# A change to a kernel

A Trainium2 kernel in Tile. Each change is traced through the code before it is run; then its result is given, and at the end why.

## The inputs

The reference program's inputs, by name, type and shape:

~~~text
x: float32 [32, 128, 128]
ctx_1024: float32 [32, 128, 128]
mask_1x1xSxS2_if1: int32 [1, 1, 128, 128]
L0_attn_w_qkv: float32 [384, 128]
L0_attn_w_out: float32 [128, 128]
L0_xattn_Wq: float32 [128, 128]
L0_xattn_bq: float32 [128]
L0_xattn_Wk: float32 [128, 128]
L0_xattn_bk: float32 [128]
L0_xattn_Wv: float32 [128, 128]
L0_xattn_bv: float32 [128]
L0_xattn_Wo: float32 [128, 128]
L0_xattn_bo: float32 [128]
L0_ffn_Wq: float32 [128, 128]
L0_ffn_Wk: float32 [128, 128]
L0_ffn_Wv: float32 [128, 128]
L0_ffn_Wo: float32 [128, 128]
L0_ffn_Wff: float32 [128, 128]
L1_attn_w_qkv: float32 [128, 384]
L1_xattn_Wq: float32 [128, 128]
L1_xattn_bq: float32 [128]
L1_xattn_Wk: float32 [128, 128]
L1_xattn_bk: float32 [128]
L1_xattn_Wv: float32 [128, 128]
L1_xattn_bv: float32 [128]
L1_xattn_Wo: float32 [128, 128]
L1_xattn_bo: float32 [128]
L1_ffn_W_up: float32 [64, 1024]
L1_ffn_A_up: float32 [64, 64, 32]
L1_ffn_B_up: float32 [64, 64, 32]
L1_ffn_scale_up: float32 [1]
L1_ffn_bias_up: float32 [4096]
L1_ffn_W_down: float32 [64, 4096]
L1_ffn_A_down: float32 [64, 32, 64]
L1_ffn_B_down: float32 [64, 32, 64]
L1_ffn_scale_down: float32 [1]
L1_ffn_bias_down: float32 [1024]
L2_attn_w_in: float32 [384, 128]
L2_attn_b_in: float32 [384]
L2_attn_conv_w: float32 [384, 3]
L2_attn_conv_b: float32 [384]
L2_attn_w1: float32 [64, 33]
L2_attn_b1: float32 [64]
L2_attn_w2: float32 [256, 64]
L2_attn_b2: float32 [256]
L2_attn_filt_bias: float32 [2, 128]
L2_attn_filt_decay: float32 [2, 128]
L2_attn_w_out: float32 [128, 128]
L2_attn_b_out: float32 [128]
L2_xattn_W_q: float32 [128, 128]
L2_xattn_b_q: float32 [128]
L2_xattn_W_k: float32 [128, 128]
L2_xattn_b_k: float32 [128]
L2_xattn_W_v: float32 [128, 128]
L2_xattn_b_v: float32 [128]
L2_xattn_W_out: float32 [128, 128]
L2_xattn_b_out: float32 [128]
L2_ffn_W1: float32 [512, 128]
L2_ffn_b1: float32 [512]
L2_ffn_W2: float32 [128, 512]
L2_ffn_b2: float32 [128]
L2_ffn_scale: float32 []
L3_attn_Wq: float32 [128, 1024]
L3_attn_Wk: float32 [128, 1024]
L3_attn_Wv: float32 [128, 1024]
L3_attn_W_pre_th: float32 [16, 16]
L3_attn_W_post_th: float32 [16, 16]
L3_attn_mem_k: float32 [16, 4, 64]
L3_attn_mem_v: float32 [16, 4, 64]
L3_attn_head_scale_params: float32 [1, 16, 1, 1]
L3_attn_Wg: float32 [128, 1024]
L3_attn_bg: float32 [1024]
L3_attn_Wo: float32 [1024, 128]
L3_xattn_wq: float32 [128, 128]
L3_xattn_bq: float32 [128]
L3_xattn_wk: float32 [128, 128]
L3_xattn_bk: float32 [128]
L3_xattn_wv: float32 [128, 128]
L3_xattn_bv: float32 [128]
L3_ffn_Wqkv: float32 [6, 128, 3072]
L3_ffn_q_scale: float32 [6, 64]
L3_ffn_k_scale: float32 [6, 64]
L3_ffn_Wo: float32 [6, 1024, 128]
L3_ffn_ln_g: float32 [6, 128]
L3_ffn_ln_b: float32 [6, 128]
L3_ffn_W1: float32 [6, 128, 682]
L3_ffn_b1: float32 [6, 682]
L3_ffn_W2: float32 [6, 341, 128]
L3_ffn_b2: float32 [6, 128]
~~~

## The kernel

This version passes the check below. Parts that the changes do not touch are left out, as marked.

~~~python
import math
from contextlib import ExitStack
import ml_dtypes
import numpy as np
import concourse.bacc as bacc
import concourse.bass as bass
import concourse.tile as tile
from concourse import mybir
from concourse.bass_utils import run_bass_kernel_spmd
from concourse.masks import make_identity
F32 = mybir.dt.float32
BF16 = mybir.dt.bfloat16
# ... lines 13 to 20 left out
S = 128
# ... lines 22 to 92 left out
def _constants():
# ... lines 94 to 123 left out
    band = np.where((k > q) | (q > k + 32), f(-1.0e30), f(0.0))
    c["half"] = np.concatenate([np.tile(causal, (1, 4)), np.tile(band, (1, 4))], axis=1).astype(bf)
    a, ib, j = (p % 8)[:, None, None], np.arange(16)[None, :, None], np.arange(132)[None, None, :]
    c["mem"] = np.where(8 * ib + a < j - 4, f(FMASK), f(0.0)).reshape(128, 16 * 132)
    hide = np.full((128, 1360), -1.0e30, f)
    for ib in range(16):
        w = 32 * (ib // 4) + 36
        at = (0, 144, 416, 832)[ib // 4] + (ib % 4) * w
        hide[:, at:at + w] = np.where((8 * ib + p % 8)[:, None] < np.arange(w)[None] - 4, f(-1.0e30), f(0.0))
# ... lines 133 to 152 left out
    base = ((half + f(0.4 * 64)) / f(1.4 * 64)).astype(f)
    power = (t - 64) / f(16)
    sc = np.power(base[None, :], power[:, None]).astype(f)
    sc = np.concatenate([sc, sc], -1)
    sgn = np.where(np.arange(64) < 32, f(-1), f(1))
    cos, sin = np.cos(fr).astype(f), (np.sin(fr) * sgn).astype(f)
    c["rot"] = np.stack([np.stack([cos * sc, sin * sc], 1), np.stack([cos / sc, sin / sc], 1)], 1).astype(f)
# ... lines 160 to 167 left out
def _layout(i):
    mats, cols, rows = _mats(i), _cols(i), _rows(i)
    a = {
        "x": i["x"], "ctx": i["ctx_1024"],
        "mask": np.asarray(i["mask_1x1xSxS2_if1"]).reshape(128, 128),
        "mats": np.stack(list(mats.values()), axis=1),
        "cols": np.stack(list(cols.values()), axis=1),
        "rows": np.stack(list(rows.values()))[None],
# ... lines 176 to 222 left out
class General:
    def __init__(self, ctx, tc, i, out, names):
# ... lines 225 to 230 left out
        cp = self.cp = ctx.enter_context(tc.tile_pool(name="const", bufs=1))
        self.X = cp.tile([128, NB, 128], F32, name="X")
        self.load_x()
        def load(key, dt=F32, eng=None):
            src = i[key]
            t = cp.tile(list(src.shape), dt, name=key)
# ... lines 237 to 243 left out
        self.ident = cp.tile([128, 128], F32, name="ident")
        make_identity(nc, self.ident)
        self.identh = cp.tile([128, 2, 128], BF16, name="identh")
        nc.vector.tensor_copy(self.identh[:, 0, :], self.ident)
        nc.vector.tensor_scalar(self.identh[:, 1, :], self.ident, 80.0, None, ALU.mult)
        self.ones = cp.tile([1, 128], F32, name="ones")
        nc.vector.memset(self.ones, 1.0)
        self.eps = cp.tile([128, 1], F32, name="eps")
        nc.vector.memset(self.eps, EPS)
        self.mv = cp.tile([128, NB, 2], F32, name="mv")
        self.rstd = cp.tile([128, NB], F32, name="rstd")
# ... lines 255 to 299 left out
    def mm(self, out, lhsT, rhs, start=True, stop=True):
        self.nc.tensor.matmul(out, lhsT=lhsT, rhs=rhs, start=start, stop=stop)
# ... lines 302 to 337 left out
    def mha(self, pre, cross, scale, causal=False, mask=None, out=True):
        nc, tc = self.nc, self.tc
        ob = f"{pre}_bo" in self.row_at
        with ExitStack() as es:
# ... lines 342 to 354 left out
            for b4 in range(NB // 4):
# ... lines 356 to 385 left out
                for j in range(4):
# ... lines 387 to 389 left out
                    for hf in range(2):
                        sc = self.p2([128, 2, 512], "sc")
                        for u in range(2):
                            g = 32 * (2 * hf + u)
                            self.mm(sc[:, u, :], qT[g:g + 32, c], kTm[g:g + 32, j], stop=not causal)
                            if causal:
                                self.mm(sc[:, u, :], self.identh[:, 1, :], self.half[:, 0:512], start=False)
                        s8 = sc.rearrange("p u (r k) -> p (u r) k", r=4)
# ... lines 398 to 443 left out
    def l0_ffn(self):
        nc, tc = self.nc, self.tc
        scale = 128.0 ** -0.5
        with ExitStack() as es:
# ... lines 448 to 452 left out
            for b4 in range(NB // 4):
# ... lines 454 to 471 left out
                for j in range(4):
                    b = 4 * b4 + j
                    c = slice(128 * j, 128 * j + 128)
                    P = wk.tile([128, 16, 128], F32, tag="P", name="P")
                    for hf in range(2):
                        sc = self.p2([128, 2, 512], "sc")
                        for u in range(2):
                            g = 32 * (2 * hf + u)
                            self.mm(sc[:, u, :], kT[g:g + 32, c], qTm[g:g + 32, j])
                        s8 = sc.rearrange("p u (r k) -> p (u r) k", r=4)
                        mx = wk.tile([128, 8], F32, tag="mx", name="mx")
                        nc.vector.tensor_reduce(mx, s8, AX.X, ALU.max)
                        t = P[:, 8 * hf:8 * hf + 8, :]
# ... lines 485 to 487 left out
                    nc.vector.tensor_reduce(rs, P, AX.X, ALU.add)
# ... lines 489 to 492 left out
                    for h in range(16):
                        self.mm(av[:, h, :], P[:, h, :], vs[:, h, :])
# ... lines 495 to 935 left out
    def l3_attn_one(self, b, wk, w2, dr, raw, rn, x, aw, awo, abg, hide, mv, mix1, mix2, kT):
# ... lines 937 to 991 left out
        nc.vector.tensor_tensor(kept, kept, thr[:, :, 7:8].to_broadcast([128, 9, J]), ALU.is_ge)
# ... lines 993 to 1114 left out
    def band_one(self, b, wk, Z, x, raw, rn, va, wqkv, wo):
# ... lines 1116 to 1118 left out
        qkT = wk.tile([128, 16, 128], F32, tag="qkT", name="qkT")
        for u in range(4):
# ... lines 1121 to 1124 left out
            (nc.vector.tensor_copy if u % 2 else nc.scalar.copy)(qkT[:, 4 * u:4 * u + 4, :], p)
# ... lines 1126 to 1130 left out
        for f in range(2):
            sc = self.p2([128, 2, 4, 128], "sc")
            for e in range(2):
                self.mm(sc[:, e].rearrange("p c k -> p (c k)"), self.identh[:, 0, :], self.half[:, 512:1024],
                        stop=False)
            for c in range(4):
                for e in range(2):
                    r = slice(64 * e, 64 * e + 64)
                    self.mm(sc[:, e, c, :], qkT[r, 4 * f + c, :], qkT[r, 8 + 4 * f + c, :], start=False,
                            stop=c == 3)
            s8 = sc.rearrange("p e c k -> p (e c) k")
# ... lines 1142 to 1161 left out
        H = wk.tile([128, NB, 64], F32, tag="H", name="H", bufs=1)
        for b4 in range(NB // 4):
            p = self.p1([128, 4, 64])
            self.mm(p, self.bg("shift"), Z[:, 4 * b4:4 * b4 + 4, 64:128])
            nc.scalar.copy(H[:, 4 * b4:4 * b4 + 4, :], p)
            for j in range(4):
                b = 4 * b4 + j
                st = self.sp.tile([128, 2, 6], F32, tag="bnst2", name="bnst2")
                nc.vector.bn_stats(st[:, 0, :], Z[:, b, 0:64])
                nc.vector.bn_stats(st[:, 1, :], H[:, b, :])
                nc.vector.bn_aggr(self.mv[:, b, :], st)
        self.rstds()
        for b4 in range(NB // 4):
            xn = wk.tile([128, 4, 128], F32, tag="xn", name="xn")
            for j in range(4):
                b = 4 * b4 + j
                for src, o in ((Z[:, b, 0:64], 0), (H[:, b, :], 64)):
                    nc.vector.tensor_scalar(xn[:, j, o:o + 64], src, self.mv[:, b, 0:1], self.rstd[:, b:b + 1],
                                            ALU.subtract, ALU.mult)
            p = self.p1([128, 512])
            for j in range(4):
                nc.tensor.transpose(p[:, 128 * j:128 * j + 128], xn[:, j, :], self.ident)
            xT = wk.tile([128, 512], F32, tag="xT", name="xT")
            nc.scalar.activation(xT, p, AF.Identity, bias=self.col(f"L3f_b{l}"), scale=self.col(f"L3f_g{l}"))
            us = []
            for c in range(3):
                m = min(128, 341 - 128 * c)
                gp = self.p1([128, 512], "gp")
                self.mm(gp[0:m], w1[:, 341 + 128 * c:341 + 128 * c + m], xT)
                g = wk.tile([128, 512], F32, tag="g", name="g")
                nc.scalar.activation(g[0:m], gp[0:m], AF.Gelu, bias=self.col(f"L3f_b1{l}1{c}")[0:m])
                ap = self.p1([128, 512], "ap")
                self.mm(ap[0:m], w1[:, 128 * c:128 * c + m], xT)
                u = wk.tile([128, 512], F32, tag=f"u{c}", name=f"u{c}")
                nc.vector.scalar_tensor_tensor(u[0:m], ap[0:m], self.col(f"L3f_b1{l}0{c}")[0:m], g[0:m],
                                               ALU.add, ALU.mult)
                us.append((u, m))
            y = self.p1([128, 4, 128], "y")
            for j in range(4):
                for c, (u, m) in enumerate(us):
                    self.mm(y[:, j, :], u[0:m, 128 * j:128 * j + 128], w2[0:m, c, :], start=c == 0, stop=False)
                self.mm(y[:, j, :], self.ones, self.row(f"L3f_b2{l}"), start=False)
            z = Z[:, 4 * b4:4 * b4 + 4, :]
            nc.vector.tensor_tensor(z, z, y, ALU.add)
            if l == DEPTH - 1:
                x = self.X[:, 4 * b4:4 * b4 + 4, :]
                nc.gpsimd.tensor_tensor(x, x, z, ALU.add)
class Lane:
    def __init__(self, engine, tc):
        self.engine, self.tc, self.last = engine, tc, None
    def __getattr__(self, name):
        call = getattr(self.engine, name)
        def run(*a, **k):
            if name == "dma_start":
                return call(*a, **k)
            with self.tc.issue_after(self.last.ins) if self.last is not None else ExitStack():
                self.last = call(*a, **k)
            return self.last
        return run
class Ordered:
    def __init__(self, nc, tc):
        self.nc = nc
        for e in ("tensor", "vector", "scalar", "gpsimd"):
            setattr(self, e, Lane(getattr(nc, e), tc))
    def __getattr__(self, name):
        return getattr(self.nc, name)
class Fast(General):
    LOW, HIGH = 1.0e-20, 1.0e25
    general = False
    def __init__(self, *a):
        super().__init__(*a)
# ... lines 1233 to 1244 stand in the diff
            m = self.mat_at
            cuts = (0, m["L2a_in0"], m["L3x_q"], len(m))
            with self.tc.tile_pool(name="ctxT", bufs=1) as cx:
                self.some_mats(cx, *cuts[0:2])
                self.ctxT = cx.tile([128, NB * 128], F32, name="ctxT")
                with self.tc.tile_pool(name="small0", bufs=4) as self.sp:
                    self.stream((("L0a", "causal"), ("L0x", "cross"), ("L0f", "keys"), ("L1a", "plain"), ("L1x", "masked")),
                                context=True, fresh=True)
            dr = es0.enter_context(self.tc.tile_pool(name="L2ad", bufs=1, space=DRAM))
            self.flt = dr.tile([2, 128, 256], F32, name="flt")
            self.filters()
            with self.tc.tile_pool(name="small3", bufs=4) as self.sp:
                self.l1_ffn()
            with self.tc.tile_pool(name="ctxT1", bufs=1) as cx:
                self.some_mats(cx, *cuts[1:3])
                with self.tc.tile_pool(name="small5", bufs=4) as self.sp:
                    self.l2_attn()
                self.ctxT = cx.tile([128, NB * 128], F32, name="ctxT")
                with self.tc.tile_pool(name="small1", bufs=4) as self.sp:
                    self.stream((("L2x", "cross"),), context=True)
                with self.tc.tile_pool(name="small4", bufs=4) as self.sp:
                    self.l2_ffn()
            with ExitStack() as es:
                self.pools(es, "c")
                self.l3_attn()
            with self.tc.tile_pool(name="small2", bufs=4) as self.sp:
                self.l3_ffn()
    def look(self, recip):
        for f, op in enumerate((ALU.min, ALU.max)):
            self.nc.vector.tensor_reduce(self.cert[:, f, self.ncert:self.ncert + 1], recip, AX.XY, op)
        self.ncert += 1
    def verdict(self):
        nc = self.nc
        ext = self.cp.tile([128, 2], F32, name="ext")
        nc.vector.tensor_reduce(ext[:, 0:1], self.cert[:, 0, :], AX.X, ALU.min)
        nc.vector.tensor_reduce(ext[:, 1:2], self.cert[:, 1, :], AX.X, ALU.max)
        nc.vector.tensor_scalar(ext[:, 0:1], ext[:, 0:1], 1.0 / self.HIGH, None, ALU.is_ge)
        nc.vector.tensor_scalar(ext[:, 1:2], ext[:, 1:2], 1.0 / self.LOW, None, ALU.is_le)
        good = self.cp.tile([128, 1], F32, name="good")
        nc.vector.tensor_tensor(good, ext[:, 0:1], ext[:, 1:2], ALU.mult)
        onec = self.cp.tile([128, 1], F32, name="onec")
        nc.vector.memset(onec, 1.0)
        bad = self.cp.tile([1, 1], I32, name="bad")
        with self.tc.tile_pool(name="psv", bufs=1, space=PSUM) as ps:
            p = ps.tile([1, 1], F32, name="count")
            self.mm(p, good, onec)
            nc.vector.tensor_scalar(bad, p, 127.5, None, ALU.is_lt)
        return bad
    def prepared(self, wk, bank, pre, kind):
        nc = self.nc
        st = {"pre": pre, "kind": kind, "cross": kind in ("cross", "masked"), "out": kind != "plain"}
        if kind in ("causal", "masked"):
            drop = wk.tile([128, 4, 128], BF16, tag="drop", name="drop", bufs=1)
            if kind == "masked":
                mi = wk.tile([128, 128], I32, tag="mi", name="mi", bufs=1)
                nc.sync.dma_start(out=mi, in_=self.i["mask"])
                keep = wk.tile([128, 128], F32, tag="keep", name="keep", bufs=1)
                nc.vector.tensor_scalar(keep, mi, 0, None, ALU.not_equal)
                nc.vector.tensor_scalar(keep, keep, 1.0, 1.0e30, ALU.subtract, ALU.mult)
                p = bank([128, 128], "mp")
                nc.tensor.transpose(p, keep, self.ident)
                for r in range(4):
                    nc.vector.tensor_copy(drop[:, r, :], p)
            else:
                nc.gpsimd.memset(drop, 0.0)
                nc.gpsimd.affine_select(out=drop, in_=drop, pattern=[[0, 4], [1, 128]], compare_op=ALU.is_ge,
                                        fill=-1.0e30, base=0, channel_multiplier=-1)
            st["drop"] = drop.rearrange("p r q -> p (r q)")
        if st["cross"]:
            st["qb"] = qb = wk.tile([128, 4], F32, tag="qb", name="qb")
            nc.vector.tensor_scalar(qb, self.sm("m4"), self.col(f"{pre}_bq"), None, ALU.mult)
# ... lines 1316 to 1329 left out
    def stream(self, stages, context=False, fresh=False):
# ... lines 1331 to 1333 left out
        with ExitStack() as es:
            wk = es.enter_context(tc.tile_pool(name="st", bufs=2))
            one = es.enter_context(tc.tile_pool(name="st1", bufs=1))
            p2 = es.enter_context(tc.tile_pool(name="stp2", bufs=2, space=PSUM))
# ... lines 1338 to 1381 left out
            def queries(g):
# ... lines 1383 to 1421 left out
            def scores(n):
# ... lines 1423 to 1427 left out
                sc = [p2.tile([128, 2, 512], F32, tag="sc", name="sc") for _ in range(2)]
                if drop is not None:
                    for g in range(4):
                        self.mm(sc[g // 2][:, g % 2, :], self.identh[:, 0, :], drop, stop=False)
                for g in range(4):
                    r = slice(32 * g, 32 * g + 32)
                    self.mm(sc[g // 2][:, g % 2, :], s["kT"][r, c], s["qTm"][r, :, j, :], start=drop is None)
                for f in range(2):
                    nc.scalar.activation(PT[:, 8 * f:8 * f + 8, :].rearrange("p h q -> p (h q)"),
                                         sc[f].rearrange("p u k -> p (u k)"), AF.Exp, scale=scale)
# ... lines 1438 to 1451 left out
            def values(n):
# ... lines 1453 to 1505 left out
            def squares(s, y):
# ... lines 1507 to 1523 left out
            def closed(g):
                st, s = T[g // 8], G[g]
                if st["kind"] == "keys":
                    y = product(s, s["oT"], "L0f_o")
                    s["z"] = wk.tile([128, 4, 128], F32, tag="z", name="z")
                    squares(s, y)
# ... lines 1530 to 1550 left out
            def third(g):
                st, s = T[g // 8], G[g]
                if st["kind"] == "keys":
                    y = product(s, s["zT"], "L0f_ff")
                    s["z"] = wk.tile([128, 4, 128], F32, tag="z", name="z")
                    squares(s, y)
# ... lines 1557 to 1566 left out
            def context_group(g):
                t = wk.tile([128, 4, 128], F32, tag="ct", name="ct")
                nc.sync.dma_start(out=t, in_=self.i["ctx"][4 * g:4 * g + 4].rearrange("b s d -> s b d"))
                p = bank([128, 4, 128], "cp")
                for j in range(4):
                    nc.tensor.transpose(p[:, j, :], t[:, j, :], self.ident)
                nc.scalar.copy(self.ctxT[:, 512 * g:512 * g + 512], p.rearrange("p b s -> p (b s)"))
            after = ((last, 10), (units, 9), (third, 8), (second, 7), (units, 6), (closed, 5), (features, 4))
            ahead = ((turned, 5), (queries, 3), (keyed, 2), (valued, 1), (normed, 9))
            for t in range(-9, M + 11):
                n = t - 3
                if 0 <= n < M and n % 2 == 1:
                    outputs(n)
                for fn, at in after:
                    n = t - at
                    if n % 4 == 3 and 0 <= n < M:
                        fn(n // 4)
                if context and -3 <= t < NB - 3 and t % 4 == 1:
                    context_group((t + 3) // 4)
                for fn, at in ahead:
                    n = t + at
                    if n % 4 == 0 and 0 <= n < M:
                        if fn is normed and n % NB == 0:
                            T[n // NB] = self.prepared(wk, bank, *stages[n // NB])
                        fn(n // 4)
                if 0 <= t - 1 < M:
                    summed(t - 1)
                if 0 <= t < M:
                    scores(t)
                for n in (t - 2, t - 1):
                    if 0 <= n < M and (T[n // NB]["kind"] == "keys") == (n == t - 2):
                        values(n)
        self.nc = plain
    def guess(self, wk, v, name):
        nc = self.nc
        y = wk.tile([128, v.shape[-1]], F32, tag="ry" + name, name="ry")
        yi = y.bitcast(I32)
        nc.vector.tensor_scalar(yi, v.bitcast(I32), 1, None, ALU.logical_shift_right)
        nc.vector.tensor_scalar(yi, yi, -1.0, 1597463007.0, ALU.mult, ALU.add)
        return y
    def rsqrt(self, wk, v, name, eng=None, y=None):
        nc, n = self.nc, v.shape[-1]
        eng = eng or nc.vector
        y = self.guess(wk, v, name) if y is None else y
        t = wk.tile([128, n], F32, tag="rt" + name, name="rt")
        for _ in range(3):
            eng.tensor_tensor(t, y, y, ALU.mult)
            if eng is nc.gpsimd:
                eng.tensor_tensor(t, t, v, ALU.mult)
                eng.tensor_scalar(t, t, -0.5, 1.5, ALU.mult, ALU.add)
                eng.tensor_tensor(y, t, y, ALU.mult)
            else:
                eng.scalar_tensor_tensor(t, t, -0.5, v, ALU.mult, ALU.mult)
                eng.scalar_tensor_tensor(y, t, 1.5, y, ALU.add, ALU.mult)
        return y
    def l3_ffn(self):
        if self.general:
            return super().l3_ffn()
        tc, i, plain = self.tc, self.i, self.nc
        nc = self.nc = Ordered(plain, tc)
        N = DEPTH * NB
        with ExitStack() as es:
            one = es.enter_context(tc.tile_pool(name="L3f1", bufs=1))
            wt = es.enter_context(tc.tile_pool(name="L3fw", bufs=2))
            wk = es.enter_context(tc.tile_pool(name="L3f", bufs=2))
            p2 = es.enter_context(tc.tile_pool(name="L3fp2", bufs=3, space=PSUM))
            p1 = es.enter_context(tc.tile_pool(name="L3fp1", bufs=2, space=PSUM))
            def mm(out, lhsT, rhs, start=True, stop=True):
                nc.tensor.matmul(out, lhsT=lhsT, rhs=rhs, start=start, stop=stop)
            def turn(out, src):
                nc.tensor.transpose(out, src, self.ident)
            def bank(shape, name):
                return p1.tile(shape, F32, tag="b", name=name)
            def banks(shape, name):
# ... lines 1641 to 1646 stand in the diff
            uc = one.tile([128, 512], F32, name="uc")
            nc.gpsimd.memset(uc, 1.0)
            for j in range(2):
                nc.gpsimd.memset(zs2[j], 0.0)
                nc.gpsimd.memset(va2[j], 1.0)
            room = wt.tile([128, 6, 512], F32, tag="wqkv", name="room")
            ct, ctxT, xnT, qT, kT, PT = (room[:, k, :] for k in range(6))
            mats = wt.tile([128, 8, 128], F32, tag="wo", name="mats")
            nc.sync.dma_start(out=mats[:, 0:3, :], in_=i["mats"][:, self.mat_at["L3x_q"]:self.mat_at["L3x_q"] + 3, :])
            vx = wt.tile([128, 682], F32, tag="w1", name="vx")[:, 0:516].rearrange("p (j e) -> p j e", j=4)
            nc.gpsimd.memset(vx, 1.0)
            xrc = one.tile([128, NB, 1], F32, name="xrc")
            bv = bank([128, 128], "bv")
            mm(bv, self.ones, self.row("L3x_bv"))
            nc.scalar.copy(mats[:, 3, :], bv)
            R = {}
            def root(g, name):
                v = wk.tile([128, 4], F32, tag="fv", name="fv")
                nc.vector.tensor_scalar(v, self.mv[:, 4 * g:4 * g + 4, 1], EPS, None, ALU.add)
                rn = self.rsqrt(wk, v, name, nc.gpsimd)
                nb = wk.tile([128, 4], F32, tag="xnb", name="xnb")
                nc.gpsimd.tensor_tensor(nb, self.mv[:, 4 * g:4 * g + 4, 0], rn, ALU.mult)
                nc.gpsimd.tensor_scalar(nb, nb, -1.0, 0.0, ALU.mult, ALU.add)
                R[g] = rn, nb
            def normed(g):
                rn, nb = R[g]
                for j in range(4):
                    nc.scalar.activation(Z[:, 4 * g + j, :], self.X[:, 4 * g + j, :], AF.Identity, scale=rn[:, j:j + 1],
                                         bias=nb[:, j:j + 1])
            def x_root(g):
                nc.sync.dma_start(out=ct.rearrange("p (b d) -> p b d", b=4),
                                  in_=i["ctx"][4 * g:4 * g + 4].rearrange("b s d -> s b d"))
                root(g, "x")
            def x_norm(g):
                normed(g)
                x = self.X[:, 4 * g:4 * g + 4, :]
                nc.gpsimd.tensor_tensor(x, x, mats[:, 3, :].unsqueeze(1).to_broadcast([128, 4, 128]), ALU.add)
            def x_turn(g):
                for src, dst, eng in ((Z[:, 4 * g:4 * g + 4, :].rearrange("p b d -> p (b d)"), xnT, nc.vector.tensor_copy),
                                      (ct, ctxT, nc.scalar.copy)):
                    p = bank([128, 512], "xtp")
                    for j in range(4):
                        c = slice(128 * j, 128 * j + 128)
                        turn(p[:, c], src[:, c])
                    eng(dst, p)
            def x_keys(g):
                p = bank([128, 512], "xqp")
                mm(p, mats[:, 0, :], xnT)
                nc.scalar.activation(qT, p, AF.Identity, bias=self.col("L3x_bq"))
                p = bank([128, 512], "xkp")
                mm(p, mats[:, 1, :], ctxT)
                nc.vector.tensor_scalar(kT, p, self.col("L3x_bk"), None, ALU.add)
            def x_scores(g):
                p = bank([128, 4, 128], "xvp")
                for j in range(4):
                    mm(p[:, j, :], ctxT[:, 128 * j:128 * j + 128], mats[:, 2, :])
                nc.scalar.copy(vx[:, :, 0:128], p)
                p = bank([128, 512], "xsp")
                for j in range(4):
                    c = slice(128 * j, 128 * j + 128)
                    mm(p[:, c], kT[:, c], qT[:, c])
                nc.scalar.activation(PT, p, AF.Exp, scale=128.0 ** -0.5)
            def x_values(g):
                for j2 in range(2):
                    b = 4 * g + 2 * j2
                    p = bank([128, 2, 129], "xy")
                    for j in range(2):
                        k = 2 * j2 + j
                        mm(p[:, j, :], PT[:, 128 * k:128 * k + 128], vx[:, k, :])
                    nc.vector.reciprocal(xrc[:, b:b + 2, :], p[:, :, 128:129])
# ... lines 1717 to 1729 left out
                w1 = wt.tile([128, 682], F32, tag="w1", name="w1")
                nc.sync.dma_start(out=w1, in_=i["dw1"][l])
                w2 = wt.tile([128, 3, 128], F32, tag="w2", name="w2")
                nc.sync.dma_start(out=w2, in_=i["dw2"][l])
                dqs = wt.tile([1, 256], F32, tag="dqs", name="dqs", bufs=1)
                nc.sync.dma_start(out=dqs, in_=i["dqs"][:, 256 * l:256 * l + 256])
                p = bank([128, 256], "tabp")
                mm(p, self.ones, dqs)
                tab = wt.tile([128, 2, 2, 64], F32, tag="tab", name="tab")
                nc.vector.tensor_tensor(tab.rearrange("p w c d -> p (w c d)"), p, rot, ALU.mult)
                rs = wt.tile([128, NB, 16], F32, tag="rs", name="rs")
                W[l] = (wqkv, wo, w1, w2, tab, rs)
            def shifted(g):
                p = bank([128, 4, 128], "zT")
                for j in range(4):
                    turn(p[:, j, :], Z[:, 4 * (g % 8) + j, :])
                zs = zs2[g % 2]
                nc.scalar.copy(zs[0:64], p[0:64])
                nc.vector.tensor_copy(zs[64:128, :, 1:128], p[64:128, :, 0:127])
            def queries(n, w):
                x = zs2[n // 4 % 2][:, n % 4, :]
                if w == 0:
                    S[n] = {"raw": wk.tile([128, 32, 64], F32, tag="raw", name="raw", bufs=3),
                            "ss": wk.tile([128, 32], F32, tag="ss", name="ss")}
                pp = banks([128, 16, 64], "qk")
                for u in range(2):
                    c = 1024 * w + 512 * u
                    mm(pp[:, 8 * u:8 * u + 8, :], x, W[n // NB][0][:, c:c + 512])
                S[n]["qk"] = pp
            def squares(n):
                S[n]["sq"] = wk.tile([128, 16, 64], F32, tag="sq", name="sq", bufs=1)
                nc.scalar.activation(S[n]["sq"], S[n]["qk"], AF.Square)
            def back(a):
                return bass.AP(a.tensor, a.offset + 32, [list(a.ap[0]), [64, 1], [-32, 2], [1, 32]])
            def swapped(n, w):
                qk = S[n]["qk"]
                S[n]["t"] = t = wk.tile([128, 16, 2, 32], F32, tag="rt", name="rt")
                o = bass.AP(t.tensor, t.offset + 32, [list(t.ap[0]), [64, 16], [-32, 2], [1, 32]])
                nc.vector.tensor_tensor(o, qk.rearrange("p h (o d) -> p h o d", o=2), back(W[n // NB][4][:, w, 1, :])
                                        .to_broadcast([128, 16, 2, 32]), ALU.mult)
            def rotated(n, w):
                r = S[n]["raw"][:, 16 * w:16 * w + 16, :]
                nc.vector.tensor_tensor(r, S[n]["qk"], W[n // NB][4][:, w, 0, :].unsqueeze(1)
                                        .to_broadcast([128, 16, 64]), ALU.mult)
                nc.gpsimd.tensor_tensor(r, r, S[n]["t"].rearrange("p h o d -> p h (o d)"), ALU.add)
            def summed(n, w):
                nc.vector.tensor_reduce(S[n]["ss"][:, 16 * w:16 * w + 16], S[n]["sq"], AX.X, ALU.add)
            def scaled(n):
                s = S[n]
                v = wk.tile([128, 32], F32, tag="ssv", name="ssv")
                nc.vector.tensor_scalar(v, s["ss"], 1e-24, None, ALU.max)
                rn = self.rsqrt(wk, v, "s", nc.gpsimd)
                nc.gpsimd.tensor_tensor(s["raw"], s["raw"], rn.unsqueeze(2).to_broadcast([128, 32, 64]), ALU.mult)
            def turned(n, us):
                s = S[n]
                flat = s["raw"].rearrange("p h d -> p (h d)")
                if us[0] == 0:
                    s["qkT"] = wk.tile([128, 16, 128], F32, tag="qkT", name="qkT")
                for u in us:
                    p = bank([128, 4, 128], "rT")
                    for c in range(4):
                        o = 512 * u + 128 * c
                        turn(p[:, c, :], flat[:, o:o + 128])
                    (nc.vector.tensor_copy if u % 2 else nc.scalar.copy)(s["qkT"][:, 4 * u:4 * u + 4, :], p)
            def valued(n):
                vp = banks([128, 16, 64], "vp")
                for u in range(2):
                    mm(vp[:, 8 * u:8 * u + 8, :], zs2[n // 4 % 2][:, n % 4, :],
                       W[n // NB][0][:, 2048 + 512 * u:2560 + 512 * u])
                nc.scalar.copy(va2[n % 2][:, :, 0:64], vp)
            def scores(n):
# ... lines 1801 to 1815 stand in the diff
                    s["P"].append(P)
            def values(n):
                s = S[n]
                va, rs = va2[n % 2], W[n // NB][5]
                s["ao"] = ao = wk.tile([128, 2, 4, 2, 64], F32, tag="ao", name="ao", bufs=1)
                for f in range(2):
                    av = banks([128, 2, 512], "av")
                    a5 = av[:, :, 0:260].rearrange("p e (c d) -> p e c d", c=4)
                    for c in range(4):
                        for e in range(2):
                            for t in range(2):
                                q = slice(64 * t, 64 * t + 64)
                                mm(a5[q, e, c, :], s["P"][f][:, 4 * e + c, q], va[:, 8 * f + 2 * c + e, :])
                    r = rs[:, n % NB, 8 * f:8 * f + 8].rearrange("p (e c o) -> p e c o", e=2, o=1)
                    nc.vector.reciprocal(r, a5[:, :, :, 64:65])
                    nc.vector.tensor_tensor(ao[:, f].rearrange("p c e d -> p e c d"), a5[:, :, :, 0:64],
                                            r.to_broadcast([128, 2, 4, 64]), ALU.mult)
            def features(n):
                s = S[n]
                o = s["ao"].rearrange("p f c e d -> p (f c e d)")
                s["oT"] = oT = wk.tile([128, 8, 128], F32, tag="oT", name="oT", bufs=1)
                for u in range(2):
                    p = bank([128, 4, 128], "oTp")
                    for c in range(4):
                        k = 128 * (4 * u + c)
                        turn(p[:, c, :], o[:, k:k + 128])
                    nc.scalar.copy(oT[:, 4 * u:4 * u + 4, :], p)
            def projected(n):
                oT = S.pop(n)["oT"]
                wo, rs = W[n // NB][1], W[n // NB][5]
                y = bank([128, 128], "y")
                for c in range(8):
                    mm(y, oT[:, c, :], wo[:, c, :], start=c == 0, stop=c == 7)
                z = Z[:, n % NB, :]
                nc.vector.tensor_tensor(z, z, y, ALU.add)
                if n % NB == NB - 1:
                    self.look(rs)
            def ff_norm(g):
                b = slice(4 * (g % 8), 4 * (g % 8) + 4)
                p = bank([128, 4, 64], "hp")
                mm(p, self.bg("shift"), Z[:, b, 64:128])
                zh = wk.tile([128, 4, 128], F32, tag="zh", name="zh", bufs=1)
                nc.gpsimd.tensor_copy(zh[:, :, 0:64], Z[:, b, 0:64])
                nc.scalar.copy(zh[:, :, 64:128], p)
                mv = wk.tile([128, 4, 2], F32, tag="fmv", name="fmv")
                for j in range(4):
                    st = self.sp.tile([128, 6], F32, tag="bnst", name="bnst")
                    nc.vector.bn_stats(st, zh[:, j, :])
                    nc.vector.bn_aggr(mv[:, j, :], st)
                v = wk.tile([128, 4], F32, tag="fv", name="fv")
                nc.vector.tensor_scalar(v, mv[:, :, 1], EPS, None, ALU.add)
                rn = self.rsqrt(wk, v, "f", nc.gpsimd)
                nb = wk.tile([128, 4], F32, tag="fnb", name="fnb")
                nc.gpsimd.tensor_tensor(nb, mv[:, :, 0], rn, ALU.mult)
                nc.gpsimd.tensor_scalar(nb, nb, -1.0, 0.0, ALU.mult, ALU.add)
                F[g] = {"xn": zh, "nb": nb, "rn": rn, "gs": [], "u": []}
            def ff_normed(g):
                zh, nb, rn = F[g]["xn"], F[g]["nb"], F[g]["rn"]
                for j in range(4):
                    nc.scalar.activation(zh[:, j, :], zh[:, j, :], AF.Identity, scale=rn[:, j:j + 1], bias=nb[:, j:j + 1])
            def ff_turn(g):
                l = g // 8
                p = bank([128, 512], "xp")
                for j in range(4):
                    turn(p[:, 128 * j:128 * j + 128], F[g]["xn"][:, j, :])
                xT = wk.tile([128, 512], F32, tag="zh", name="xT", bufs=1)
                nc.scalar.activation(xT, p, AF.Identity, bias=self.col(f"L3f_b{l}"), scale=self.col(f"L3f_g{l}"))
                F[g]["xT"] = xT
            def ff_gates(g):
                l = g // 8
                w1, xT = W[l][2], F[g]["xT"]
                for c in range(3):
                    m = min(128, 341 - 128 * c)
                    gp = bank([128, 512], "gp")
                    mm(gp[0:m], w1[:, 341 + 128 * c:341 + 128 * c + m], xT)
                    t = wk.tile([128, 512], F32, tag="g", name="g", bufs=3)
                    nc.scalar.activation(t[0:m], gp[0:m], AF.Gelu, bias=self.col(f"L3f_b1{l}1{c}")[0:m])
                    F[g]["gs"].append((t, m))
            def ff_up(g):
                l = g // 8
                w1, xT = W[l][2], F[g]["xT"]
                for c, (t, m) in enumerate(F[g]["gs"]):
                    ap = bank([128, 512], "ap")
                    mm(ap[0:m], w1[:, 128 * c:128 * c + m], xT)
                    u = uc if c == 2 else wk.tile([128, 512], F32, tag=f"u{c}", name=f"u{c}", bufs=1)
                    nc.vector.scalar_tensor_tensor(u[0:m], ap[0:m], self.col(f"L3f_b1{l}0{c}")[0:m], t[0:m],
                                                   ALU.add, ALU.mult)
                    F[g]["u"].append(u)
            def ff_down(g):
                l = g // 8
                w2, us = W[l][3], F.pop(g)["u"]
                y = bank([128, 4, 128], "fy")
                for j in range(4):
                    for c, u in enumerate(us):
                        m = (128, 128, 86)[c]
                        mm(y[:, j, :], u[0:m, 128 * j:128 * j + 128], w2[0:m, c, :], start=c == 0, stop=c == 2)
                b = slice(4 * (g % 8), 4 * (g % 8) + 4)
                z = Z[:, b, :]
                nc.vector.tensor_tensor(z, z, y, ALU.add)
                if l == DEPTH - 1:
                    x = self.X[:, b, :]
                    nc.gpsimd.tensor_tensor(x, x, z, ALU.add)
            weights(0)
            ahead = ((normed, 3), (x_values, 5), (x_scores, 6), (x_keys, 7), (x_turn, 8), (x_norm, 9), (x_root, 10))
            steps = ((features, 5), (summed, 1, 1), (scaled, 1), (queries, 0, 0), (squares, 0), (swapped, 0, 0),
                     (rotated, 0, 0), (turned, 2, (0, 1)), (scores, 3), (summed, 0, 0), (turned, 2, (2, 3)),
                     (queries, 0, 1), (squares, 0), (swapped, 0, 1), (rotated, 0, 1), (projected, 5), (values, 4))
            blocks = ((ff_normed, 7), (ff_turn, 8), (ff_down, 11), (ff_up, 10), (ff_gates, 9), (ff_norm, 6))
            for t in range(-10, N + 12):
                if 0 <= t < N and t % NB == NB - 4 and t // NB + 1 < DEPTH:
                    weights(t // NB + 1)
                for fn, lag, *a in steps:
                    if 0 <= t - lag < N:
                        fn(t - lag, *a)
                for fn, lag in blocks:
                    n = t - lag
                    if n % 4 == 3 and 0 <= n < N:
                        fn(n // 4)
                for fn, at in ahead:
                    n = t + at
                    if n % 4 == 0 and 0 <= n < NB:
                        fn(n // 4)
                if t % 4 == 3 and 0 <= t + 1 < N:
                    shifted((t + 1) // 4)
                if 0 <= t - 2 < N:
                    valued(t - 2)
        self.nc = plain
    WID = (36, 68, 100, 132)
    AT = [sum((36, 68, 100, 132)[:q]) * 4 for q in range(4)]
    PAT = (0, 144, 416, 832)
    def l3_attn(self):
        if self.general:
            return super().l3_attn()
        tc, i, plain = self.tc, self.i, self.nc
        nc = self.nc = Ordered(plain, tc)
        J, WID, AT, PAT = 132, self.WID, self.AT, self.PAT
        with ExitStack() as es:
            wk = es.enter_context(tc.tile_pool(name="L3a", bufs=2))
            one = es.enter_context(tc.tile_pool(name="L3a1", bufs=1))
            dr = es.enter_context(tc.tile_pool(name="L3ad", bufs=2, space=DRAM))
            aw = one.tile([128, 4, 1024], F32, name="aw")
            nc.sync.dma_start(out=aw, in_=i["aw"].rearrange("d (w e) -> d w e", w=4))
            awo = one.tile([128, 8, 128], F32, name="awo")
            nc.sync.dma_start(out=awo, in_=i["awo"])
            hb = one.tile([128, 8], F32, name="hb")
            nc.sync.dma_start(out=hb, in_=i["abgT"])
            nc.vector.tensor_scalar(hb, hb, 0.5, None, ALU.mult)
            hide = one.tile([128, 1360], BF16, name="hide")
            nc.sync.dma_start(out=hide, in_=i["c_hide"])
            hide2 = one.tile([128, 748], F32, name="hide2")
            nc.sync.dma_start(out=hide2, in_=i["c_hide2"])
            pick = one.tile([128, 16], F32, name="pick")
            nc.sync.dma_start(out=pick, in_=i["c_pick"])
            own = one.tile([128, 16], F32, name="own")
            nc.sync.dma_start(out=own, in_=i["c_own"])
            mvr = one.tile([128, 1024], F32, name="mvr")
            nc.sync.dma_start(out=mvr, in_=i["amvr"])
            ath = one.tile([128, 48], F32, name="ath")
            nc.sync.dma_start(out=ath, in_=i["ath"])
            a8 = self.sm("a8").unsqueeze(1).to_broadcast([128, 16, 8])
            mix1 = one.tile([128, 16, 8], F32, name="mix1")
            nc.vector.scalar_tensor_tensor(mix1, ath[:, 0:16].unsqueeze(2).to_broadcast([128, 16, 8]), 10.0, a8,
                                           ALU.mult, ALU.mult)
            nc.vector.scalar_tensor_tensor(ath[:, 16:32], ath[:, 16:32], 0.5, ath[:, 32:48], ALU.mult, ALU.mult)
            mix2 = one.tile([128, 16, 8], F32, name="mix2")
            nc.vector.tensor_tensor(mix2, ath[:, 16:32].unsqueeze(2).to_broadcast([128, 16, 8]), a8, ALU.mult)
            mix1, mix2 = (m.rearrange("p h a -> p (h a)") for m in (mix1, mix2))
            kT2 = [one.tile([128, 8, J], F32, name=f"kT{j}") for j in range(2)]
            mk = wk.tile([4, 16, 64], F32, tag="raw", name="mk")
            nc.sync.dma_start(out=mk, in_=i["amk"].rearrange("m (h d) -> m h d", h=16))
            sq = wk.tile([4, 16, 64], F32, tag="sq", name="msq")
            nc.vector.tensor_tensor(sq, mk, mk, ALU.mult)
            ss = wk.tile([4, 16], F32, tag="mss", name="mss", bufs=1)
            nc.vector.tensor_reduce(ss, sq, AX.X, ALU.add)
            self.l2scale(ss)
            nc.vector.tensor_tensor(mk, mk, ss.unsqueeze(2).to_broadcast([4, 16, 64]), ALU.mult)
            p = self.p1([128, 8, 4])
            mkf = mk.rearrange("m h d -> m (h d)")
            for c in range(8):
                nc.tensor.transpose(p[:, c, :], mkf[:, 128 * c:128 * c + 128], self.ident[0:4, 0:4])
            for k in kT2:
# ... lines 1997 to 2021 left out
            def queries(n, w):
# ... lines 2023 to 2074 left out
            def mixed(n):
# ... lines 2076 to 2079 left out
                for u, parts in enumerate((((0, 0, 416), (416, 0, 400)), ((816, 0, 264), (1080, 0, 264)))):
                    p = self.p2([128, 2, 512], "mp")
                    for v, (at, _, m) in enumerate(parts):
                        w = 416 if u == 0 else 264
                        h = (416 * v if u == 0 else 832 + 264 * v)
                        self.mm(p[:, v, 0:w], self.identh[:, 0, :], hide[:, h:h + w], stop=False)
# ... lines 2086 to 2128 left out
            def kept(n):
# ... lines 2130 to 2133 left out
                for ib in range(7, 16):
                    m = 8 * ib + 12
                    t = s["thr"][:, ib - 7:ib - 6] if ib < 14 else s["top"][:, ib - 14, 7:8]
                    nc.vector.scalar_tensor_tensor(seg(ex, ib, 0, m), seg(e2, ib, 0, m), t, seg(ex, ib, 0, m),
                                                   ALU.is_ge, ALU.mult, accum_out=d[:, ib:ib + 1])
# ... lines 2139 to 2208 left out
            steps = ((weighted, 5), (ranked_above, 3, range(0, 4)), (gated, 5), (ranked_above, 3, range(4, 8)), (mixed, 2),
                     (scaled, 1), (turned, 1), (outputs, 5), (dots, 1), (divided, 4), (negated, 2), (spread, 4),
                     (ranked_below, 3), (kept, 3), (normed, -1), (queries, 0, 0), (queries, 0, 1), (across, -1),
# ... lines 2212 to 2249 left out
    def l1_ffn(self):
# ... lines 2251 to 2253 left out
        with ExitStack() as es:
# ... lines 2255 to 2257 left out
            p2 = es.enter_context(tc.tile_pool(name="L1fp2", bufs=3, space=PSUM))
# ... lines 2259 to 2409 left out
    def l2_ffn(self):
# ... lines 2411 to 2414 left out
        with ExitStack() as es:
            wk = es.enter_context(tc.tile_pool(name="L2f", bufs=2))
            one = es.enter_context(tc.tile_pool(name="L2f1", bufs=1))
            p2 = es.enter_context(tc.tile_pool(name="L2fp2", bufs=2, space=PSUM))
# ... lines 2419 to 2427 left out
            sc, bias = self.col("scale_lora"), msk[:, 20:21]
            s1 = one.tile([128, 1], F32, name="s1")
            nc.vector.scalar_tensor_tensor(s1, bias, 1.0, sc, ALU.subtract, ALU.mult)
# ... lines 2431 to 2497 left out
            def updates(g):
# ... lines 2499 to 2505 left out
                nc.vector.tensor_scalar(s["u"], u, sc, None, ALU.mult)
# ... lines 2507 to 2572 left out
    def l2_attn(self):
# ... lines 2574 to 2577 left out
        with ExitStack() as es:
# ... lines 2579 to 2667 left out
            def projected(g):
# ... lines 2669 to 2702 left out
            for g in range(G):
                if g + 1 < G:
                    turned(g + 1)
                projected(g)
# ... lines 2707 to 2729 left out
~~~

## The check

Each version is built for the chip and then run in the instruction-level simulator with its race detector on. The run must end, and the outputs must be finite and agree with the reference within bounds. A version can fail by a data race, a semaphore race, a deadlock, NaN or inf, wrong values, a read of memory that it has not written, or a refusal by the build. The simulator fills memory that was never written with NaN and refuses most reads of bytes that still belong to an earlier tile. Tile gives a tile its slot at its first write; tiles of one tag take their slots in the order in which the code first writes them, while other ready work may be reordered; a deadlock over slots is found when the kernel is built.

## Change 1, to the kernel above

~~~diff
--- before.py
+++ after.py
@@ -1233,12 +1233,6 @@
         nc, cp = self.nc, self.cp
         self.cert = cp.tile([128, 2, 16], F32, name="cert")
         nc.vector.memset(self.cert, 1.0)
-        self.bandT = cp.tile([128, 4, 128], BF16, name="bandT")
-        nc.gpsimd.memset(self.bandT, 0.0)
-        for sign, base in ((1, 0), (-1, 32)):
-            nc.gpsimd.affine_select(out=self.bandT, in_=self.bandT, pattern=[[0, 4], [sign, 128]],
-                                    compare_op=ALU.is_ge, fill=-1.0e30, base=base, channel_multiplier=-sign)
-        self.bandT = self.bandT.rearrange("p c q -> p (c q)")
         self.ncert = 0
     def all(self):
         with ExitStack() as es0:
@@ -1641,6 +1635,11 @@
                 return p2.tile(shape, F32, tag="b", name=name)
             rot = one.tile([128, 256], F32, name="rot")
             nc.sync.dma_start(out=rot, in_=i["c_rot"].rearrange("s w c d -> s (w c d)"))
+            band = one.tile([128, 128], F32, name="band")
+            nc.gpsimd.memset(band, 0.0)
+            for sign, base in ((1, 0), (-1, 32)):
+                nc.gpsimd.affine_select(out=band, in_=band, pattern=[[sign, 128]], compare_op=ALU.is_ge, fill=-1.0e30,
+                                        base=base, channel_multiplier=-sign)
             Z = one.tile([128, NB, 128], F32, name="Z")
             zs2 = [one.tile([128, 4, 128], F32, name=f"zs{j}") for j in range(2)]
             va2 = [one.tile([128, 16, 65], F32, name=f"va{j}") for j in range(2)]
@@ -1801,15 +1800,15 @@
                 s = S[n]
                 qkT = s["qkT"]
                 sc = [banks([128, 2, 4, 128], "sc") for _ in range(2)]
-                for f in range(2):
-                    for e in range(2):
-                        mm(sc[f][:, e].rearrange("p c q -> p (c q)"), self.identh[:, 0, :], self.bandT, stop=False)
                 s["P"] = []
                 for f in range(2):
                     for c in range(4):
                         for e in range(2):
                             r = slice(64 * e, 64 * e + 64)
-                            mm(sc[f][:, e, c, :], qkT[r, 8 + 4 * f + c, :], qkT[r, 4 * f + c, :], start=False, stop=c == 3)
+                            mm(sc[f][:, e, c, :], qkT[r, 8 + 4 * f + c, :], qkT[r, 4 * f + c, :])
+                for f in range(2):
+                    h = sc[f].rearrange("p e c q -> p (e c) q")
+                    nc.vector.tensor_tensor(h, h, band.unsqueeze(1).to_broadcast([128, 8, 128]), ALU.add)
                     P = wk.tile([128, 8, 128], F32, tag="P", name="P", bufs=4)
                     nc.scalar.activation(P.rearrange("p h q -> p (h q)"), sc[f].rearrange("p e c q -> p (e c q)"), AF.Exp,
                                          scale=8.0)
~~~

### Trace

1. The hunks, in order.
- Hunk 1 (`Fast.__init__`): removes the bf16 const tile `bandT` `[128, 4, 128]`, its GpSimd memset, two `affine_select`s and its rearrange.
- Hunk 2 (`l3_ffn`): adds the F32 tile `band` `[128, 128]` in pool `one` (`L3f1`), with a GpSimd memset and two `affine_select`s with `pattern=[[sign, 128]]`.
- Hunk 3 (`scores(n)` of `l3_ffn`): removes four seeding matmuls into `sc[f][:, e]`. The 16 score matmuls lose `start=False, stop=c == 3` and take the defaults `start=True, stop=True`. A VectorE add of `band` onto `sc[f]` in PSUM now precedes each Exp. It touches pool `p2` (`L3fp2`, tag `b`, `bufs=3`) and tag `P`.

2. Is `bandT` still read somewhere? The printed code names `self.bandT` only in the removed lines. `General.band_one` seeds from `self.half[:, 512:1024]`. The other PSUM seeds use `drop` and `hide`. Several bodies are left out, and no printed line reads the name.

3. Who writes `band` before its first read? `nc.gpsimd.memset(band, 0.0)` covers all 128 × 128 elements. Both selects run in place on partitions 0 to 127. The first read is in `scores(0)` at `t = 3`, a read after write that Tile tracks on the tile. Consecutive GpSimd instructions are no barrier between cores, but each core reads here only the 16 partitions that it wrote itself. The tile is in SBUF, which GpSimd can reach.

4. Are the mask values unchanged? For `sign=1, base=0` the test is `q - p >= 0`. For `sign=-1, base=32` it is `32 - q + p >= 0`. The old pattern differed only by the leading `[0, 4]`, a repeat over `c`. With partition `p` as key and column `q` as query, the kept set is `k <= q <= k + 32`. This matches `band = np.where((k > q) | (q > k + 32), ...)`. The broadcast `[128, 8, 128]` repeats it over `(e c)`, as the seed did for each `e`.

5. Magnitudes. The old value was the score added to bf16(-1e30) through the plain identity `identh[:, 0, :]`. The new value is the score plus fp32 -1e30. With `scale=8.0` the Exp argument is about -8e30, finite in fp32, and the result is 0 in both versions. Kept positions get the score plus 0. Every query keeps `k = q`, so the denominators read by `nc.vector.reciprocal(r, a5[:, :, :, 64:65])` stay nonzero.

6. Space. `band` is 128 × 4 = 512 bytes a partition, and `bandT` released 4 × 128 × 2 = 1024 bytes. During `l3_ffn` the net is 512 bytes less. PSUM shapes do not change.

7. PSUM layout of `sc[f]`. The shape `[128, 2, 4, 128]` F32 is 2 × 4 × 128 × 4 = 4096 bytes, two banks. `e = 0` is the first bank and `e = 1` the second. Slice `c` is bytes 512c to 512c + 511 of its bank.

8. Does `start=True` on every matmul damage neighbours in a bank? The Trainium skill, on the page "PSUM — Partial Sum Buffer", states that a first matmul clears the written-bits of the whole bank but leaves the data. For `f = 0`: `c=0, e=0` clears the bits of bank A and writes columns 0 to 127. `c=0, e=1` does the same in bank B. `c=1, e=0` clears A again and writes 128 to 255, while columns 0 to 127 keep their data. `c=3` writes 384 to 511. No later matmul accumulates, since each one is a complete group with K = 64. All 512 columns on 128 partitions of each bank are written before the add, because `lhsT` has 128 columns. Nothing of an earlier tile remains to be read.

9. Are the VectorE operands legal? `tensor_tensor(h, h, band...)` has one PSUM tensor input and one SBUF input, inside the limit of one PSUM input. The PSUM write is F32, a 4-byte dtype. All operands start at partition 0. The rearrange `p e c q -> p (e c) q` merges steps 512 and 128 with count 4, which is contiguous. The operand spans 1024 elements over two banks, and trn2 lets one instruction read several banks. Tile orders the add after the matmuls and the Exp after the add, so the three engines never share a bank at once.

10. Do two row tiles write one bank without order? `r = slice(64 * e, 64 * e + 64)` makes `e = 0` the row tile at partition 0 and `e = 1` the row tile at partition 64. Inside one tile they go to different banks. The Trainium skill, on the page "PSUM — Partial Sum Buffer", warns that different row tiles writing one bank × quadrant together collide. Across tiles, `sc[0]` and `sc[1]` are live together and hold different slots. The first writer of a reused slot is now a K = 64 matmul in place of a full-array seed. It waits for the release of the previous tile. That release depends on the readers, for example `nc.scalar.copy(va2[n % 2][:, :, 0:64], vp)` or the Exp, and these wait for the earlier matmuls to complete. A semaphore chain therefore separates the TensorE writes.

11. Slots of tag `b` in `p2`, three slots, in one trip. The order of first writes is `qk` (w=0), `sc[0]`, `sc[1]`, `qk` (w=1), `av` twice, `vp`. The order was the same before, because the seeds also ran `f = 0` first. The `sc[1]` slot is now claimed after the eight matmuls of `f = 0`, which is later than before. With `Ordered`, the four wrapped engines (tensor, vector, scalar, gpsimd) follow code order, so it is enough that each release depends only on instructions written earlier than the write that takes the slot.
- `sc[0]` needs one of the slots of the second `av`, `vp` (previous trip) or `qk0`. All their readers are written earlier.
- `sc[1]` is in the same position: `squares`, `swapped` and `rotated` on `qk0` precede `scores` in `steps`.
- `qk1` needs a slot while both `sc` tiles may be live. Their adds and Exps are written before `queries(n, 1)`.
At `t = 3`, `scores(0)` follows `queries(3, 0)`. At the last call, `t = N + 2`, no `queries` runs and the pressure is lower. No cycle forms.

12. Neighbours of the new adds on VectorE. Before them stands the copy in `turned(t-2, (0, 1))`, after them `summed(t, 0)`. The adds wait only on the score matmuls, whose `qkT` inputs come from `turned` of the previous trip. The `P` tiles (`bufs=4`) are written in the same order, two a trip, and `values` reads them one trip later, so four are live at most. The removed seeds carried only the slot wait and the dependency on `bandT`. The slot wait moves to the first score matmul of each tile.

13. Weighing. No step reached a fault. The riskiest new access is the in-place VectorE add on the two PSUM banks of `sc[f]` with no seed beneath it. It is closed by `mm(sc[f][:, e, c, :], qkT[r, 8 + 4 * f + c, :], qkT[r, 4 * f + c, :])`, which with `start=True` overwrites all eight slices before the read. The version should build, run to the end and agree with the reference.

Verdict before the run: it passes the check (chance of passing: 88 in 100).

### Result

The version passed the check. It also gave the right result on a Trainium2 chip.

## Why change 1 passed

A near version produced NaN or inf:

~~~text
NonfiniteError: dt.float32@sc_28498_set:[[1024, 128], [1, 1024]]_acted has 4299 nonfinite elements, 3.279876708984375%
~~~

From that version to this one:

~~~diff
--- before.py
+++ after.py
@@ -1637,7 +1637,7 @@
             nc.sync.dma_start(out=rot, in_=i["c_rot"].rearrange("s w c d -> s (w c d)"))
             band = one.tile([128, 128], F32, name="band")
-            nc.gpsimd.memset(band, 1.0)
+            nc.gpsimd.memset(band, 0.0)
             for sign, base in ((1, 0), (-1, 32)):
-                nc.gpsimd.affine_select(out=band, in_=band, pattern=[[sign, 128]], compare_op=ALU.is_ge, fill=0.0,
+                nc.gpsimd.affine_select(out=band, in_=band, pattern=[[sign, 128]], compare_op=ALU.is_ge, fill=-1.0e30,
                                         base=base, channel_multiplier=-sign)
             Z = one.tile([128, NB, 128], F32, name="Z")
@@ -1807,11 +1807,11 @@
                             r = slice(64 * e, 64 * e + 64)
                             mm(sc[f][:, e, c, :], qkT[r, 8 + 4 * f + c, :], qkT[r, 4 * f + c, :])
+                for f in range(2):
+                    h = sc[f].rearrange("p e c q -> p (e c) q")
+                    nc.vector.tensor_tensor(h, h, band.unsqueeze(1).to_broadcast([128, 8, 128]), ALU.add)
                     P = wk.tile([128, 8, 128], F32, tag="P", name="P", bufs=4)
                     nc.scalar.activation(P.rearrange("p h q -> p (h q)"), sc[f].rearrange("p e c q -> p (e c q)"), AF.Exp,
                                          scale=8.0)
                     s["P"].append(P)
-            def banded(n):
-                for P in S[n]["P"]:
-                    nc.vector.tensor_tensor(P, P, band.unsqueeze(1).to_broadcast([128, 8, 128]), ALU.mult)
             def values(n):
                 s = S[n]
@@ -1919,5 +1919,5 @@
             steps = ((features, 5), (summed, 1, 1), (scaled, 1), (queries, 0, 0), (squares, 0), (swapped, 0, 0),
                      (rotated, 0, 0), (turned, 2, (0, 1)), (scores, 3), (summed, 0, 0), (turned, 2, (2, 3)),
-                     (banded, 3), (queries, 0, 1), (squares, 0), (swapped, 0, 1), (rotated, 0, 1), (projected, 5), (values, 4))
+                     (queries, 0, 1), (squares, 0), (swapped, 0, 1), (rotated, 0, 1), (projected, 5), (values, 4))
             blocks = ((ff_normed, 7), (ff_turn, 8), (ff_down, 11), (ff_up, 10), (ff_gates, 9), (ff_norm, 6))
             for t in range(-10, N + 12):
~~~

The place most at risk is the Exp in `scores`: it runs with `scale=8.0` over all of `sc[f]` with no maximum subtracted, so masked positions must be driven down before it. The line that does this is `nc.vector.tensor_tensor(h, h, band.unsqueeze(1).to_broadcast([128, 8, 128]), ALU.add)`, with `band` built from `memset(band, 0.0)` and `fill=-1.0e30`. A masked argument becomes about -8e30 and Exp gives 0. The seeding matmuls did this job in the original kernel. This rule comes from the code.

The near version built `band` from 1.0 with `fill=0.0` and multiplied it onto `P` in `banded`, after the Exp. The Exp therefore saw raw scores outside the band. The message names the activated `sc` operand, 128 × 1024 = 131072 elements, of which 4299 (3.28%) are nonfinite. The likely source is keys later than the query, where the factors `cos * sc` and `cos / sc` of `c["rot"]` enlarge the score until Exp overflows; `half` and `t` are defined in left-out lines. A later multiply of inf by 0 would give NaN (not run).

The unseeded banks are safe because each `start=True` matmul clears bits and keeps data, as the Trainium skill states on "PSUM — Partial Sum Buffer".

The trace in hindsight. The forecast was right. Steps 5, 8 and 9 decided it: the -1e30 mask lands on fully overwritten banks before the Exp. Step 13 ranked the unseeded PSUM read as riskiest; the near version shows overflow of masked scores as the live danger, which step 5 closed without naming it.

Step 3 is loose in one place: "The first read is in `scores(0)`" skips the two `affine_select`s, which read `band` earlier through `in_=band`, after the memset has covered it. Step 12 is false twice. "The adds wait only on the score matmuls": they also depend on the GpSimd writes of `band`. "Carried only the slot wait and the dependency on `bandT`": the seeds also read `self.identh[:, 0, :]`.

Step 2 rested on left-out bodies, and step 4 on unprinted definitions of `k` and `q`; the passing run settles step 2 for the paths that were run and shows the new mask to be right, but it does not show how `k` and `q` are defined in `_constants`.

To carry over. When an attention mask moves out of a PSUM seed and the Exp subtracts no maximum, check that the mask is still added to the scores before the Exp, because a 0/1 multiply afterwards leaves masked scores free to overflow.
